# A change to a kernel

A Trainium2 kernel in raw Bass. Each change is traced through the code before it is run; then its result is given, and at the end why.

## The inputs

From the reference program:

~~~python
kernel_name = 'mk_adj_ffn_d1_adj_r2_e8e964'
~~~

The reference program's inputs, by name, type and shape:

~~~text
x: float32 [32, 256, 128]
adj: float32 [32, 256, 256]
nodemask: float32 [32, 256]
L0_gnn_W: float32 [128, 128]
L0_gnn_b: float32 [128]
L0_gnn_a1: float32 [128]
L0_gnn_a2: float32 [128]
L0_gnn_att_b: float32 []
L0_ffn_gate_w: float32 [128, 16]
L0_ffn_gate_b: float32 [16]
L0_ffn_w1: float32 [16, 128, 256]
L0_ffn_b1: float32 [16, 256]
L0_ffn_w2: float32 [16, 256, 128]
L0_ffn_b2: float32 [16, 128]
L0_ffn_gamma: float32 [128]
L0_ffn_beta: float32 [128]
~~~

## The kernel

This version passes the check below. Parts that the changes do not touch are left out, as marked.

~~~python
from contextlib import ExitStack
import concourse.bass as bass
from concourse import mybir
F32 = mybir.dt.float32
BF16 = mybir.dt.bfloat16
I32 = mybir.dt.int32
U32 = mybir.dt.uint32
ALU = mybir.AluOpType
ACT = mybir.ActivationFunctionType
AX = mybir.AxisListType.X
P = 128
D = 128
GRAPHS, NODES = 32, 256
TPG = NODES // P
PAIRS = GRAPHS // 2
RSQRT_BITS = 0x5F3759DF
GUESS_BITS = RSQRT_BITS - (1 << 30) - (1 << 22)
TPP = 2 * TPG
TILES = GRAPHS * TPG
TOKENS = GRAPHS * NODES
XCHUNKS = ((0, 4), (4, 8)) + tuple((lo, lo + 8) for lo in range(8, TILES, 8))
EARLY_X = 3
TPX = max(hi - lo for lo, hi in XCHUNKS)
EXPERTS, HID, TOPK = 16, 256, 2
assert EXPERTS == PAIRS
FC = HID // P
BT = 256
TPB = BT // P
ITEMS = TOKENS * TOPK
FULL = (ITEMS - EXPERTS * (BT - 1)) // BT + 1
TAILS = (ITEMS - FULL * BT) // P + EXPERTS - 1
UNITS = FULL + TAILS
AHEAD = FULL - TAILS
ORDER = tuple(range(AHEAD)) + tuple(b for i in range(TAILS) for b in (AHEAD + i, FULL + i))
IN_RING = 11
RING = 4
OUT_RING = 8
CAP = TOKENS + P
PAD_ROW = EXPERTS * CAP
RES, TO, WEIGHT = D, 2 * D, 2 * D + 1
RW = 2 * D + 2
HA = D + 2
GT = 4
GROUPS = TILES // GT
CRING = 4
GOT_RING = 6
STORE_LAG = 3
CBANKS = 4
DVE_FROM = 1
LOOP_FROM, LOOP_TO = 4, PAIRS - 2
SCATTERS = TPP * TOPK
EPS = 1e-5
def begun(turn, ago=1):
    return not isinstance(turn, int) or turn >= ago
def tiles_of(u):
    return TPB if ORDER[u] < FULL else 1
def sent(u, ring):
    return sum(tiles_of(v) for v in range(u % ring, u + 1, ring))
def valid(pair):
    return not isinstance(pair, int) or 0 <= pair < PAIRS
def build(nc, x, adj, nodemask, gnn_w, gnn_b, gnn_a1, gnn_a2, att_b, gate_w, gate_b, w1, w2, b1, b2, gamma, beta, out):
    ctx = ExitStack()
    with ctx:
        def sb(name, shape, dt=F32):
            return ctx.enter_context(nc.sbuf_tensor(name, shape, dt))
        def sem(name):
            return ctx.enter_context(nc.semaphore(name))
        sorted_x = nc.dram_tensor("sorted_x", (PAD_ROW + P, RW), F32, kind="Internal").ap()
        token_y = nc.dram_tensor("token_y", (TOKENS * TOPK, D), F32, kind="Internal").ap()
        ident_aug = sb("ident_aug", [P, HA])
        ident = ident_aug[:, 0:P]
        before = sb("before", [P, P], BF16)
# ... lines 73 to 81 left out
        eps_t = sb("eps_t", [P, 1])
# ... lines 83 to 89 left out
        w_aug = sb("w_aug", [P, HA])
        u1_bc = sb("u1_bc", [P, P])
        h_bias = sb("h_bias", [1, HA])
        att_b_sb = sb("att_b_sb", [1, 1])
# ... lines 94 to 97 left out
        gamma_bc = sb("gamma_bc", [P, D])
# ... lines 99 to 101 left out
        xmid = sb("xmid", [P, TILES, D])
# ... lines 103 to 109 left out
        xnT = sb("xnT", [P, TPP * P])
        h_sb = sb("h_sb", [P, 2, 2, TPG, HA])
# ... lines 112 to 145 left out
        w2_sb = sb("w2_sb", [P, EXPERTS, FC * D])
        w1_sb = sb("w1_sb", [P, IN_RING, HID])
        b1_sb = sb("b1_sb", [P, FC, EXPERTS])
        b2_bc = sb("b2_bc", [P, EXPERTS, D])
        xbT = sb("xbT", [P, RING, BT])
        hid = sb("hid", [P, RING, FC, BT])
        yb = sb("yb", [P, OUT_RING, TPB, D])
        got = sb("got", [P, GOT_RING, GT, TOPK, D])
        st3 = sb("st3", [P, CRING, GT, 6])
        mv3 = sb("mv3", [P, CRING, GT, 2])
        rs3 = sb("rs3", [P, CRING, 3, GT])
        z = sb("z", [P, CRING, GT, D])
        res = sb("res", [P, CRING, GT, D])
        psum = ctx.enter_context(nc.psum_tensor("psum", [P, 8, 512], F32))
        xT_ps, adjT_ps, h_ps, s1_ps, agg_ps, route_ps = (
            psum[:, 0, :], psum[:, 1:3, :], psum[:, 3, :], psum[:, 4, :], psum[:, 5:7, :], psum[:, 7, :])
        agg_v = agg_ps[:, :, 0:TPG * (D + 1)].rearrange("p g (t c) -> p g t c", c=D + 1)
        h_v = h_ps[:, 0:TPG * HA].rearrange("p (t c) -> p t c", c=HA)
        gate_v = route_ps[:, 0:TPP * EXPERTS].rearrange("p (t e) -> p t e", e=EXPERTS)
        rank_v = route_ps[:, TPP * EXPERTS:2 * TPP * EXPERTS].rearrange("p (t e) -> p t e", e=EXPERTS)
        total_v = route_ps[:, 2 * TPP * EXPERTS:(2 * TPP + 1) * EXPERTS]
        weights_in, consts_in, late_in, w2_in = (
            sem("weights_in"), sem("consts_in"), sem("late_in"), sem("w2_in"))
        const_done, gate_ready = sem("const_done"), sem("gate_ready")
        pool_step, dve_step = sem("pool_step"), sem("dve_step")
        setup_pe, setup_dve = sem("setup_pe"), sem("setup_dve")
# ... lines 172 to 175 left out
        adjT_g, h_g, s1_done, h_sb_g, sig_g, att_g = (
            sem("adjT_g"), sem("h_g"), sem("s1_done"), sem("h_sb_g"), sem("sig_g"), sem("att_g"))
# ... lines 178 to 190 left out
        yb_out = [sem(f"yb_out{q}") for q in range(OUT_RING)]
        b1_in, b2_in = sem("b1_in"), sem("b2_in")
        got_in = [sem(f"got_in{q}") for q in range(GOT_RING)]
        summed, y_done, std_done, shift_done, z_done, scaled, res_done = (
            sem("summed"), sem("y_done"), sem("std_done"), sem("shift_done"), sem("z_done"), sem("scaled"), sem("res_done"))
        dve_added = sem("dve_added")
        res_out = [sem(f"res_out{q}") for q in range(CRING)]
        pool_passed, dve_passed, sp_passed = sem("pool_passed"), sem("dve_passed"), sem("sp_passed")
        def free_after(i, slot):
            return 16 * SCATTERS * ((i - slot) // 2)
# ... lines 201 to 205 left out
        def load_x(engine, c):
            lo, hi = XCHUNKS[c]
            engine.dma_start(xmid[:, lo:hi, :].rearrange("p (g t) c -> p g (t c)", t=TPG), x_v[:, lo // TPG:hi // TPG, :]).then_inc(x_in[c], 16)
        def load_w1(engine, u):
            e = engine.value_load(tab[0:1, P + ORDER[u]:P + ORDER[u] + 1], min_val=0, max_val=EXPERTS - 1)
            engine.dma_start(w1_sb[:, u % IN_RING, :], w1[bass.ds(e, 1), :, :].rearrange("a p c -> p (a c)")
                             ).then_inc(w1_in[u % IN_RING], 16)
        @block.sync
        def _(sp):
            for dst, src in ((w_raw[:, :], gnn_w), (vec[:, 0:1], gnn_a1.rearrange("(p a) -> p a", a=1)),
                             (vec[:, 1:2], gnn_a2.rearrange("(p a) -> p a", a=1)),
                             (vec[:, 2:3], gnn_b.rearrange("(p a) -> p a", a=1)),
                             (h_bias[:, 0:D], gnn_b.rearrange("(a c) -> a c", a=1)),
                             (att_b_sb[:, :], att_b.rearrange("(a c) -> a c", a=1))):
                sp.dma_start(dst, src).then_inc(weights_in, 16)
            sp.dma_start(mask_rows[:, :], nodemask).then_inc(consts_in, 16)
            def load_adj(i):
                for p in range(2):
                    if begun(i):
                        sp.wait_ge(adjT_g, 2 * i + p - 1)
                    sp.dma_start(adj_in[:, p, :, :].rearrange("p t n -> p (t n)"), adj_v[2 * i + p, :, :]).then_inc(adj_in_s[p], 16)
            def load_w2(e):
                sp.dma_start(w2_sb[:, bass.ds(e, 1), :], w2[bass.ds(e, 1), :, :].rearrange("a p c -> p a c")
                             ).then_inc(w2_in, 16)
            load_adj(0)
            for dst, src in ((gate_w_sb[:, :], gate_w), (gate_last[:, :], gate_w[D - 1, :].partition_broadcast(P)),
                             (gate_b_bc[:, :], gate_b.partition_broadcast(P)),
                             (gamma_bc[:, :], gamma.partition_broadcast(P)),
                             (beta_bc[:, :], beta.partition_broadcast(P))):
                sp.dma_start(dst, src).then_inc(late_in, 16)
            for c in range(EARLY_X, len(XCHUNKS)):
                load_x(sp, c)
            load_w2(0)
            with sp.Fori(1, PAIRS) as i:
                load_adj(i)
                load_w2(i)
            sp.dma_start(b1_sb[:, :, :], b1).then_inc(b1_in, 16)
            sp.dma_start(b2_bc[:, :, :], b2.partition_broadcast(P)).then_inc(b2_in, 16)
            sp.dma_start(sorted_x[PAD_ROW:PAD_ROW + P, :], pad_rows[:, :]).then_inc(filled, 16)
            sp.wait_ge(fill_done, 1)
            for e in range(0, EXPERTS, 2):
                row = sp.value_load(fill_row[0:1, e:e + 1], min_val=0, max_val=PAD_ROW - P)
                sp.dma_start(sorted_x[bass.ds(row, P), :], pad_rows[:, :]).then_inc(filled, 16)
            sp.wait_ge(table_done, 1)
            def load_unit(u):
                q, n = u % IN_RING, tiles_of(u)
                row = sp.value_load(tab[0:1, ORDER[u]:ORDER[u] + 1], min_val=0, max_val=PAD_ROW + P - n * P)
                if u >= IN_RING:
                    v = u - IN_RING
                    sp.wait_ge(yb_out[v % OUT_RING], 16 * sent(v, OUT_RING))
                    sp.sem_inc(sp_passed, 1)
                sp.dma_start(xb[:, q, 0:n, :], sorted_x[bass.ds(row, n * P), :].rearrange("(p t) c -> p t c", t=n)
                             ).then_inc(unit_in[q], 16)
# ... lines 259 to 269 left out
            def load_group(g):
                q = g % GOT_RING
                if g >= GOT_RING:
                    sp.wait_ge(summed, g - GOT_RING + 1)
                sp.dma_start(got[:, q, :, :, :].rearrange("p (g t) k c -> p g (t k c)", t=TPG),
                             token_v[:, g * GT // TPG:(g + 1) * GT // TPG, :]).then_inc(got_in[q], 16)
# ... lines 276 to 280 left out
        def _(pool):
# ... lines 282 to 315 left out
            def scatter(slot):
                for t in range(TPP):
                    for k in range(TOPK):
                        pool.indirect_dma_start(
                            sorted_x, bass.IndirectOffsetOnAxis(ap=rows[:, slot, t, k:k + 1], axis=0),
                            xrow[:, slot, k, t, :], None).then_inc(scattered[slot], 16)
            def turn(i, slot):
                pool.wait_ge(xrow_done, i + 1)
                pool.wait_ge(rows_done, i + 1)
                pool.sem_inc(pool_passed, 1)
                scatter(slot)
# ... lines 327 to 331 left out
            def send(u):
                q, h = u % IN_RING, u % OUT_RING
                pool.wait_ge(yb_done, u + 1)
                pool.sem_inc(pool_passed, 1)
                for t in range(tiles_of(u)):
                    pool.indirect_dma_start(
                        token_y, bass.IndirectOffsetOnAxis(ap=xb[:, q, t, TO:TO + 1].bitcast(I32), axis=0),
                        yb[:, h, t, :], None, bounds_check=ITEMS - 1, oob_is_err=False).then_inc(yb_out[h], 16)
            for u in range(UNITS):
                send(u)
            def finish(i):
                q = i % CRING
                pool.wait_ge(z_done, i + 1)
                g.tensor_tensor(z[:, q, :, :], z[:, q, :, :], gamma_bc[:, None, :].broadcast_to([P, GT, D]), ALU.mult
                                ).then_inc(scaled, 1)
                if i >= CRING:
                    pool.wait_ge(res_out[q], 16 * (i // CRING))
                pool.wait_ge(scaled, i + 1)
                g.tensor_tensor(res[:, q, 0:DVE_FROM, :], z[:, q, 0:DVE_FROM, :],
                                xmid[:, i * GT:i * GT + DVE_FROM, :], ALU.add).then_inc(res_done, 1)
            for i in range(GROUPS):
                finish(i)
        @block.scalar
        def _(act):
# ... lines 356 to 366 left out
            def transposed2(i):
                act.wait_ge(x2T_done, i + 1)
                if begun(i):
                    act.wait_ge(gate_done, i)
                act.copy(xn2T[0:D - 1, :], xT_ps[0:D - 1, :]).then_inc(x2T_copied, 1)
            def keep(i, slot):
                if begun(i, 2):
                    act.wait_ge(scattered[slot], free_after(i, slot))
                act.copy(xrow[:, slot, :, :, TO].bitcast(I32), result_row[:, :, bass.ds(i * TPP, TPP)])
                act.copy(xrow[:, slot, 1, :, 0:D], xn2[:, :, :])
                act.copy(xrow[:, slot, 0, :, 0:2 * D].rearrange("p t (a c) -> p t a c", c=D),
                         xn2[:, :, None, :].broadcast_to([P, TPP, 2, D])).then_inc(x_kept, 1)
            def weigh(i, slot):
                act.wait_ge(chosen_done, i + 1)
                for k in range(TOPK):
                    last = act.activation(xrow[:, slot, k, :, WEIGHT], lead[:, :], ACT.Sigmoid, scale=1.0 - 2.0 * k)
                last.then_inc(xrow_done, 1)
            def transposed(i):
                act.wait_ge(xT_done, i + 1)
                if begun(i):
                    act.wait_ge(h_g, 2 * i)
                act.copy(xnT[0:D - 1, :], xT_ps[0:D - 1, :]).then_inc(xT_copied, 1)
            def keep_h(i, p, slot):
                act.wait_ge(h_g, 2 * i + p + 1)
                if begun(i, 2):
                    act.wait_ge(agg_g, 2 * i + p - 3)
                act.copy(h_sb[:, slot, p, :, :], h_v).then_inc(h_sb_g, 1)
            def sigmoids(i, slot):
                act.wait_ge(s1_done, i + 1)
                for p in range(2):
                    act.wait_ge(h_sb_g, 2 * i + p + 1)
                    if begun(i):
                        act.wait_ge(att_g, 2 * i + p - 1)
                    for t in range(TPG):
                        last = act.activation(sig[:, p, t, :], s1_ps[:, p * NODES:(p + 1) * NODES], ACT.Sigmoid,
                                              bias=h_sb[:, slot, p, t, HA - 1:HA])
                    last.then_inc(sig_g, 1)
# ... lines 404 to 412 left out
            def turn(m, slot):
                if valid(m + 1):
                    keep_h(m + 1, 0, 1 - slot)
                if valid(m - 2):
                    transposed2(m - 2)
                if valid(m + 2):
                    norm1(m + 2)
                if valid(m + 1):
                    keep_h(m + 1, 1, 1 - slot)
                    sigmoids(m + 1, 1 - slot)
                if valid(m + 2):
                    transposed(m + 2)
                if valid(m - 2):
                    keep(m - 2, slot)
                if valid(m - 1):
                    norm2(m - 1)
                if valid(m - 2):
                    weigh(m - 2, slot)
# ... lines 431 to 445 left out
            def relu(u):
                n = tiles_of(u) * P
                e = bass.ds(act.value_load(tab[0:1, P + ORDER[u]:P + ORDER[u] + 1], min_val=0, max_val=EXPERTS - 1), 1)
                act.wait_ge(l1_done, u + 1)
                if u >= RING:
                    act.wait_ge(l2_done, u - RING + 1)
                for c in range(FC):
                    last = act.activation(hid[:, u % RING, c, 0:n], psum[:, 2 + u % 2, c * BT:c * BT + n], ACT.Relu,
                                          bias=b1_sb[:, c, e])
                last.then_inc(hid_done, 1)
# ... lines 456 to 458 left out
                relu(u)
                if u + IN_RING < UNITS:
                    load_w1(act, u + IN_RING)
            def deviation(g):
                q = g % CRING
                act.wait_ge(y_done, g + 1)
                act.activation(rs3[:, q, 0, :], mv3[:, q, :, 1], ACT.Sqrt, bias=eps_t[:, :]).then_inc(std_done, 1)
            def normalise(g):
                q = g % CRING
                act.wait_ge(shift_done, g + 1)
                if g >= CRING:
                    act.wait_ge(res_done, g - CRING + 1)
                    act.wait_ge(dve_added, g - CRING + 1)
                for t in range(GT):
                    last = act.activation(z[:, q, t, :], psum[:, g % CBANKS, t * D:(t + 1) * D], ACT.Identity,
                                          bias=rs3[:, q, 2, t:t + 1], scale=rs3[:, q, 1, t:t + 1])
                last.then_inc(z_done, 1)
            def store_group(g):
                q = g % CRING
                act.wait_ge(res_done, g + 1)
                act.wait_ge(dve_added, g + 1)
                act.dma_start(out_v[:, g * GT // TPG:(g + 1) * GT // TPG, :],
                              res[:, q, :, :].rearrange("p (g t) c -> p g (t c)", t=TPG)).then_inc(res_out[q], 16)
            act.activation(warm[:, :], eps_t[:, :], ACT.Sqrt)
            for g in range(GROUPS):
                deviation(g)
                if g >= STORE_LAG:
                    store_group(g - STORE_LAG)
                normalise(g)
            for g in range(GROUPS - STORE_LAG, GROUPS):
                store_group(g)
        @block.vector
        def _(dve):
            v = nc.vector
            steps = [0]
            def step(instruction):
                instruction.then_inc(dve_step, 1)
                steps[0] = steps[0] + 1
                return steps[0]
            def setup_weights():
                dve.wait_ge(weights_in, 16 * 6)
                v.tensor_copy(a1_bc[:, :], vec[:, 0:1].broadcast_to([P, P])).then_inc(setup_dve, 1)
                v.tensor_tensor(vec[:, 3:4], vec[:, 0:1], vec[:, 1:2], ALU.add).then_inc(setup_dve, 1)
                v.tensor_scalar(w_less[:, :], w_raw[:, :], w_raw[:, D - 1:D], None, ALU.subtract).then_inc(setup_dve, 1)
                v.memset(h_bias[:, D:D + 1], 1.0).then_inc(setup_dve, 1)
                v.memset(e_last[:, 0:P - 1], 0.0).then_inc(setup_dve, 1)
                v.memset(e_last[:, P - 1:P], 1.0).then_inc(setup_dve, 1)
                dve.wait_ge(const_done, 16)
                v.tensor_copy(ident_aug[:, D + 1:D + 2], vec[:, 1:2]).then_inc(setup_dve, 1)
                step(v.tensor_copy(count[:, :], first_row[:, :]))
            def setup_projection():
                dve.wait_ge(setup_pe, 1)
                v.tensor_tensor(h_bias[:, D + 1:D + 2], psum[0:1, 3, 0:1], att_b_sb[:, :], ALU.add
                                ).then_inc(setup_dve, 1)
                dve.wait_ge(setup_pe, 2)
                n = step(v.tensor_copy(mask_t[:, :].rearrange("p (g t) -> p t g", t=TPG),
                                       psum[:, 1, 0:TILES].rearrange("p (t g) -> p t g", t=TPG)))
                v.tensor_copy(u1_bc[:, :], psum[:, 2, 0:P]).then_inc(setup_dve, 1)
                dve.wait_ge(setup_pe, 3)
                v.tensor_copy(w_aug[:, :], psum[:, 0, 0:HA]).then_inc(setup_dve, 1)
                dve.wait_ge(dve_step, n)
                step(v.tensor_tensor(mask_sq[:, :], mask_t[:, :], mask_t[:, :], ALU.mult))
            def setup_gate():
                dve.wait_ge(late_in, 16 * 5)
                n = step(v.tensor_tensor(gate_aug[:, 0, :], gate_w_sb[:, :], gate_last[:, :], ALU.subtract))
                dve.wait_ge(dve_step, n)
                v.scalar_tensor_tensor(out=gate_aug[:, 1, :], in0=gate_b_bc[:, :], scalar=ident[:, D - 1:D],
                                       in1=gate_aug[:, 0, :], op0=ALU.mult, op1=ALU.add).then_inc(gate_ready, 1)
            def stats_of(c):
                lo, hi = XCHUNKS[c]
# ... lines 529 to 546 left out
            def by_graph(cols, i):
                return cols[:, bass.ds(i * TPP, TPP)].rearrange("p (g t) -> p g t", t=TPG)
            def row_numbers(i):
                dve.wait_ge(rank_done, i + 1)
                return step(v.tensor_tensor(row_of[:, :, :], rank_v, count[:, None, :].broadcast_to([P, TPP, EXPERTS]),
                                            ALU.add))
            def pick(n):
                dve.wait_ge(dve_step, n)
                v.tensor_tensor(count[:, :], count[:, :], total_v, ALU.add).then_inc(ranks_used, 1)
                return step(v.tensor_tensor(picked[:, :, :, :], onehot[:, :, :, :],
                                            row_of[:, :, None, :].broadcast_to([P, TPP, TOPK, EXPERTS]), ALU.mult))
            def place(i, slot, n):
                if begun(i, 2):
                    dve.wait_ge(scattered[slot], free_after(i, slot))
                dve.wait_ge(dve_step, n)
                with nc.allow_low_precision(reason="whole numbers below 2**24 are summed in float32, then stored as int32"):
                    v.tensor_reduce(rows[:, slot, :, :], picked[:, :, :, :], axis=AX, op=ALU.add).then_inc(rows_done, 1)
# ... lines 564 to 615 left out
            def half_bits(n):
                dve.wait_ge(dve_step, n)
                return step(v.tensor_scalar(bits[:, 0, :], var_eps[:, :].bitcast(I32), 1, None, ALU.arith_shift_right))
            def first_guess(n):
                dve.wait_ge(dve_step, n)
                return step(v.tensor_scalar(bits[:, 1, :], bits[:, 0, :], -1.0, float(GUESS_BITS), ALU.mult, ALU.add))
            guesses = [bits[:, 1, :].bitcast(F32), newton[:, 2, :], newton[:, 3, :], rs2[:, 0, :]]
            def square(k, n):
                dve.wait_ge(dve_step, n)
                return step(v.tensor_tensor(newton[:, 0, :], guesses[k], guesses[k], ALU.mult))
            def times_variance(n):
                dve.wait_ge(dve_step, n)
                return step(v.tensor_tensor(newton[:, 1, :], newton[:, 0, :], var_eps[:, :], ALU.mult))
            def better_guess(k, n):
                dve.wait_ge(dve_step, n)
                return step(v.scalar_tensor_tensor(out=guesses[k + 1], in0=newton[:, 1, :], scalar=1.5, in1=guesses[k],
                                                   op0=ALU.add, op1=ALU.mult))
            def shift2(n):
                dve.wait_ge(dve_step, n)
                v.scalar_tensor_tensor(out=rs2[:, 1, :], in0=mv2[:, :, 0], scalar=-1.0, in1=rs2[:, 0, :],
                                       op0=ALU.mult, op1=ALU.mult).then_inc(rstd2_done, 1)
            def largest(i):
                dve.wait_ge(gate_done, i + 1)
                dve.sem_inc(dve_passed, 1)
                for t in range(TPP):
                    n = step(v.max(m8[:, t, :], gate_v[:, t, :]))
                return n
# ... lines 643 to 651 left out
            def one_hot(n):
                dve.wait_ge(dve_step, n)
                return step(v.tensor_tensor(
                    onehot[:, :, :, :],
                    i8[:, :, 0:TOPK].rearrange("p t (k a) -> p t k a", a=1).broadcast_to([P, TPP, TOPK, EXPERTS]),
                    iota_e[:, None, None, :].broadcast_to([P, TPP, TOPK, EXPERTS]), ALU.is_equal))
            def choose(n):
                dve.wait_ge(dve_step, n)
                v.tensor_tensor(chosen[:, :, :], onehot[:, :, 0, :], onehot[:, :, 1, :], ALU.add).then_inc(chosen_done, 1)
# ... lines 661 to 688 left out
            def turn(m, slot):
                residual_and_place(m, 1 - slot)
                norm_and_route(m, variance_and_attention(m))
# ... lines 692 to 784 left out
            def unit_x(u):
                n = tiles_of(u) * P
                dve.wait_ge(xbT_ps_done, u + 1)
                if u >= RING:
                    dve.wait_ge(l1_done, u - RING + 1)
                v.tensor_copy(xbT[:, u % RING, 0:n], psum[:, u % 2, 0:n]).then_inc(xbT_done, 1)
            def unit_y(u):
                q, h, n = u % IN_RING, u % OUT_RING, tiles_of(u)
                e = bass.ds(dve.value_load(tab[0:1, P + ORDER[u]:P + ORDER[u] + 1], min_val=0, max_val=EXPERTS - 1), 1)
                if u >= OUT_RING:
                    dve.wait_ge(yb_out[h], 16 * sent(u - OUT_RING, OUT_RING))
                dve.wait_ge(l2_done, u + 1)
                s = step(v.tensor_tensor(
                    yb[:, h, 0:n, :], psum[:, 4 + u % 2, 0:n * D].rearrange("p (t c) -> p t c", c=D),
                    b2_bc[:, e, :].broadcast_to([P, n, D]), ALU.add))
                dve.wait_ge(dve_step, s)
                for t in range(n):
                    last = v.scalar_tensor_tensor(out=yb[:, h, t, :], in0=yb[:, h, t, :],
                                                  scalar=xb[:, q, t, WEIGHT:WEIGHT + 1],
                                                  in1=xb[:, q, t, RES:RES + D], op0=ALU.mult, op1=ALU.add)
                last.then_inc(yb_done, 1)
            def add_beta(k):
                tiles = xmid[:, bass.ds(k * GT, GT), :]
                v.tensor_tensor(tiles, tiles, beta_bc[:, None, :].broadcast_to([P, GT, D]), ALU.add)
            dve.wait_ge(table_done, 1)
            dve.wait_ge(b2_in, 16)
            for u in range(UNITS + 2):
                if u < UNITS:
                    unit_x(u)
                if u >= 2:
                    unit_y(u - 2)
                if u % 3 == 2 and u // 3 < GROUPS:
                    add_beta(u // 3)
            def stats(g):
                dve.wait_ge(summed, g + 1)
                dve.sem_inc(dve_passed, 1)
                for t in range(GT):
                    n = step(v.bn_stats(st3[:, g % CRING, t, :], psum[:, g % CBANKS, t * D:(t + 1) * D]))
                return n
            def aggregate(g, n):
                dve.wait_ge(dve_step, n)
                for t in range(GT):
                    last = v.bn_aggr(mv3[:, g % CRING, t, :], st3[:, g % CRING, t, :])
                last.then_inc(y_done, 1)
            def shift(g):
                q = g % CRING
                dve.wait_ge(std_done, g + 1)
                n = step(v.reciprocal(rs3[:, q, 1, :], rs3[:, q, 0, :]))
                dve.wait_ge(dve_step, n)
                for t in range(GT):
                    last = v.tensor_scalar(rs3[:, q, 2, t:t + 1], mv3[:, q, t, 0:1], rs3[:, q, 1, t:t + 1], -1.0,
                                           ALU.mult, ALU.mult)
                last.then_inc(shift_done, 1)
            def finish(g):
                q = g % CRING
                dve.wait_ge(scaled, g + 1)
                if g >= CRING:
                    dve.wait_ge(res_out[q], 16 * (g // CRING))
                v.tensor_tensor(res[:, q, DVE_FROM:GT, :], z[:, q, DVE_FROM:GT, :],
                                xmid[:, g * GT + DVE_FROM:(g + 1) * GT, :], ALU.add).then_inc(dve_added, 1)
            for g in range(GROUPS + 2):
                if g < GROUPS:
                    n = stats(g)
                if 1 <= g <= GROUPS:
                    shift(g - 1)
                if g < GROUPS:
                    aggregate(g, n)
                if g >= 2:
                    finish(g - 2)
        @block.tensor
        def _(pe):
            mm, tr = nc.tensor.matmul, nc.tensor.transpose
            pe.wait_ge(const_done, 16)
            pe.wait_ge(setup_dve, 7)
            mm(psum[0:1, 3, 0:1], vec[:, 2:3], vec[:, 3:4], start=True, stop=True).then_inc(setup_pe, 1)
            mm(psum[:, 2, 0:P], w_less[:, :], a1_bc[:, :], start=True, stop=True)
            pe.wait_ge(consts_in, 16)
            for t in range(TPG):
                last = tr(psum[:, 1, t * GRAPHS:(t + 1) * GRAPHS], mask_rows[:, :].rearrange("g (p t) -> g p t", t=TPG)[:, :, t],
                          ident[0:GRAPHS, 0:GRAPHS])
            last.then_inc(setup_pe, 1)
            mm(psum[:, 0, 0:HA], w_less[:, :], ident_aug[:, :], start=True, stop=False)
            pe.wait_ge(setup_dve, 8)
            mm(psum[:, 0, 0:HA], e_last[:, :], h_bias[:, :], start=False, stop=True).then_inc(setup_pe, 1)
            pe.wait_ge(setup_dve, 10)
            def transpose_x(i):
                pe.wait_ge(xn_done, i + 1)
                if begun(i, 4):
                    pe.wait_ge(x2T_copied, i - 3)
                for t in range(TPP):
                    last = tr(xT_ps[:, t * P:(t + 1) * P], xn[:, t, :], ident[:, :])
                last.then_inc(xT_done, 1)
            def transpose_adj(i):
                for p in range(2):
                    pe.wait_ge(adj_in_s[p], 16 * (i + 1))
                    if begun(i):
                        pe.wait_ge(att_g, 2 * i + p - 1)
                    for jt in range(TPG):
                        for it in range(TPG):
                            last = tr(adjT_ps[:, p, jt * NODES + it * P:jt * NODES + (it + 1) * P],
                                      adj_in[:, p, it, :].rearrange("p (j u) -> p j u", u=TPG)[:, :, jt], ident[:, :])
                    last.then_inc(adjT_g, 1)
            def project(i, p):
                if p == 0:
                    pe.wait_ge(xT_copied, i + 1)
                if begun(i) or p:
                    pe.wait_ge(h_sb_g, 2 * i + p)
                for t in range(TPG):
                    c = (p * TPG + t) * P
                    last = mm(h_v[:, t, :], xnT[:, c:c + P], w_aug[:, :], start=True, stop=True)
                last.then_inc(h_g, 1)
            def project_s1(i):
                if begun(i):
                    pe.wait_ge(sig_g, 2 * i)
                mm(s1_ps, u1_bc[:, :], xnT[:, :], start=True, stop=True).then_inc(s1_done, 1)
            def aggregate(i, slot):
                if begun(i):
                    pe.wait_ge(xmid_done, i)
                for p in range(2):
                    pe.wait_ge(h_sb_g, 2 * i + p + 1)
                    pe.wait_ge(att_g, 2 * i + p + 1)
                    for it in range(TPG):
                        for jt in range(TPG):
                            last = mm(agg_v[:, p, it, :], att[:, p, jt, it * P:(it + 1) * P], h_sb[:, slot, p, jt, 0:D + 1],
                                      start=(jt == 0), stop=(jt == TPG - 1))
                    last.then_inc(agg_g, 1)
            def transpose_x2(i, fronts):
                pe.wait_ge(xn2_done, i + 1)
                pe.wait_ge(xT_copied, fronts)
                for t in range(TPP):
                    last = tr(xT_ps[:, t * P:(t + 1) * P], xn2[:, t, :], ident[:, :])
                last.then_inc(x2T_done, 1)
            def gate(i):
                if not begun(i):
                    pe.wait_ge(gate_ready, 1)
                pe.wait_ge(x2T_copied, i + 1)
                if begun(i):
                    pe.wait_ge(ranks_used, i)
                for t in range(TPP):
                    last = mm(gate_v[:, t, :], xn2T[:, t * P:(t + 1) * P], gate_aug[:, 1, :], start=True, stop=True)
                last.then_inc(gate_done, 1)
# ... lines 926 to 933 left out
                last.then_inc(rank_done, 1)
            def turn(m, slot):
                if valid(m + 1):
                    project(m + 1, 0)
                if valid(m) and begun(m):
                    transpose_adj(m)
                if valid(m - 3):
                    rank(m - 3)
                if valid(m - 2):
                    transpose_x2(m - 2, m + 2 if not isinstance(m, int) else min(m + 2, PAIRS))
                if valid(m + 1):
                    project_s1(m + 1)
                    project(m + 1, 1)
                if valid(m - 2):
                    gate(m - 2)
                if valid(m + 2):
                    transpose_x(m + 2)
                if valid(m):
                    aggregate(m, slot)
# ... lines 953 to 965 left out
            def turn_x(u):
                q = u % IN_RING
                pe.wait_ge(unit_in[q], 16 * (u // IN_RING + 1))
                if u >= 2:
                    pe.wait_ge(xbT_done, u - 1)
                for t in range(tiles_of(u)):
                    last = tr(psum[:, u % 2, t * P:(t + 1) * P], xb[:, q, t, 0:D], ident[:, :])
                last.then_inc(xbT_ps_done, 1)
# ... lines 974 to 993 left out
                last.then_inc(l2_done, 1)
            def expert_of(u):
                return bass.ds(pe.value_load(tab[0:1, P + ORDER[u]:P + ORDER[u] + 1], min_val=0, max_val=EXPERTS - 1), 1)
            pe.wait_ge(w2_in, 16 * EXPERTS)
            e1 = e2 = None
            for u in range(UNITS + 2):
                e0 = expert_of(u) if u < UNITS else None
# ... lines 1001 to 1007 left out
            def add_pair(g):
                q, bank = g % GOT_RING, g % CBANKS
                pe.wait_ge(got_in[q], 16 * (g // GOT_RING + 1))
                if g >= CBANKS:
                    pe.wait_ge(z_done, g - CBANKS + 1)
                y_v = psum[:, bank, :].rearrange("p (t c) -> p t c", c=D)
                mm(y_v, ident[:, :], got[:, q, :, 0, :], start=True, stop=False)
                mm(y_v, ident[:, :], got[:, q, :, 1, :], start=False, stop=True).then_inc(summed, 1)
            for g in range(GROUPS):
                add_pair(g)
def kernel(x, adj, nodemask, L0_gnn_W, L0_gnn_b, L0_gnn_a1, L0_gnn_a2, L0_gnn_att_b, L0_ffn_gate_w, L0_ffn_gate_b,
           L0_ffn_w1, L0_ffn_b1, L0_ffn_w2, L0_ffn_b2, L0_ffn_gamma, L0_ffn_beta):
    import numpy as np
    import concourse.bacc as bacc
    from concourse.bass_utils import run_bass_kernel_spmd
    w1, w2 = np.asarray(L0_ffn_w1), np.asarray(L0_ffn_w2)
    w2 = w2.reshape(EXPERTS, FC, P, D).transpose(0, 2, 1, 3).reshape(EXPERTS, P, FC * D)
    b1 = np.asarray(L0_ffn_b1).reshape(EXPERTS, FC, P).transpose(2, 1, 0)
    arrays = dict(
        x=x, adj=adj, nodemask=nodemask, gnn_w=L0_gnn_W, gnn_b=L0_gnn_b, gnn_a1=L0_gnn_a1, gnn_a2=L0_gnn_a2,
        att_b=np.asarray(L0_gnn_att_b).reshape(1), gate_w=L0_ffn_gate_w, gate_b=L0_ffn_gate_b, w1=w1, w2=w2,
        b1=b1, b2=np.asarray(L0_ffn_b2),
        gamma=L0_ffn_gamma, beta=L0_ffn_beta)
    arrays = {f"{name}_dram": np.ascontiguousarray(a) for name, a in arrays.items()}
    nc = bacc.Bacc("TRN2", target_bir_lowering=False, num_devices=1)
    args = [nc.dram_tensor(name, a.shape, F32, kind="ExternalInput").ap() for name, a in arrays.items()]
    out = nc.dram_tensor("out_dram", (GRAPHS, NODES, D), F32, kind="ExternalOutput").ap()
# ... lines 1035 to 1037 left out
~~~

## The check

Each version is built for the chip and then run in the instruction-level simulator with its race detector on. The run must end, and the outputs must be finite and agree with the reference within bounds. A version can fail by a data race, a semaphore race, a deadlock, NaN or inf, wrong values, a read of memory that it has not written, or a refusal by the build. The simulator fills memory that was never written with NaN and refuses most reads of bytes that still belong to an earlier tile.

## Change 1, to the kernel above

~~~diff
--- before.py
+++ after.py
@@ -40,13 +40,13 @@
 RES, TO, WEIGHT = D, 2 * D, 2 * D + 1
 RW = 2 * D + 2
 HA = D + 2
+W2_AT = TPG * HA
 GT = 4
 GROUPS = TILES // GT
 CRING = 4
 GOT_RING = 6
 STORE_LAG = 3
 CBANKS = 4
-DVE_FROM = 1
 LOOP_FROM, LOOP_TO = 4, PAIRS - 2
 SCATTERS = TPP * TOPK
 EPS = 1e-5
@@ -66,6 +66,7 @@
         def sem(name):
             return ctx.enter_context(nc.semaphore(name))
         sorted_x = nc.dram_tensor("sorted_x", (PAD_ROW + P, RW), F32, kind="Internal").ap()
+        b2_even = nc.dram_tensor("b2_even", (EXPERTS, D), F32, kind="Internal").ap()
         token_y = nc.dram_tensor("token_y", (TOKENS * TOPK, D), F32, kind="Internal").ap()
         ident_aug = sb("ident_aug", [P, HA])
         ident = ident_aug[:, 0:P]
@@ -150,12 +151,14 @@
         xbT = sb("xbT", [P, RING, BT])
         hid = sb("hid", [P, RING, FC, BT])
         yb = sb("yb", [P, OUT_RING, TPB, D])
+        w2_raw = w1_sb[:, 0:2, :]
+        centre = hid[:, 0, 0, 0:P]
+        b2_raw = hid[:, 1, 0, 0:EXPERTS]
+        b2_less = hid[0:EXPERTS, 2, 0, 0:D]
         got = sb("got", [P, GOT_RING, GT, TOPK, D])
-        st3 = sb("st3", [P, CRING, GT, 6])
-        mv3 = sb("mv3", [P, CRING, GT, 2])
+        squares = sb("squares", [P, 2, GT, D])
         rs3 = sb("rs3", [P, CRING, 3, GT])
         z = sb("z", [P, CRING, GT, D])
-        res = sb("res", [P, CRING, GT, D])
         psum = ctx.enter_context(nc.psum_tensor("psum", [P, 8, 512], F32))
         xT_ps, adjT_ps, h_ps, s1_ps, agg_ps, route_ps = (
             psum[:, 0, :], psum[:, 1:3, :], psum[:, 3, :], psum[:, 4, :], psum[:, 5:7, :], psum[:, 7, :])
@@ -164,8 +167,9 @@
         gate_v = route_ps[:, 0:TPP * EXPERTS].rearrange("p (t e) -> p t e", e=EXPERTS)
         rank_v = route_ps[:, TPP * EXPERTS:2 * TPP * EXPERTS].rearrange("p (t e) -> p t e", e=EXPERTS)
         total_v = route_ps[:, 2 * TPP * EXPERTS:(2 * TPP + 1) * EXPERTS]
-        weights_in, consts_in, late_in, w2_in = (
-            sem("weights_in"), sem("consts_in"), sem("late_in"), sem("w2_in"))
+        weights_in, consts_in, late_in = sem("weights_in"), sem("consts_in"), sem("late_in")
+        w2_in = [sem(f"w2_in{p}") for p in range(2)]
+        b2_ready, b2_kept = sem("b2_ready"), sem("b2_kept")
         const_done, gate_ready = sem("const_done"), sem("gate_ready")
         pool_step, dve_step = sem("pool_step"), sem("dve_step")
         setup_pe, setup_dve = sem("setup_pe"), sem("setup_dve")
@@ -191,9 +195,8 @@
         yb_out = [sem(f"yb_out{q}") for q in range(OUT_RING)]
         b1_in, b2_in = sem("b1_in"), sem("b2_in")
         got_in = [sem(f"got_in{q}") for q in range(GOT_RING)]
-        summed, y_done, std_done, shift_done, z_done, scaled, res_done = (
-            sem("summed"), sem("y_done"), sem("std_done"), sem("shift_done"), sem("z_done"), sem("scaled"), sem("res_done"))
-        dve_added = sem("dve_added")
+        summed, squared, square_sums, std_done, z_done, res_done = (
+            sem("summed"), sem("squared"), sem("square_sums"), sem("std_done"), sem("z_done"), sem("res_done"))
         res_out = [sem(f"res_out{q}") for q in range(CRING)]
         pool_passed, dve_passed, sp_passed = sem("pool_passed"), sem("dve_passed"), sem("sp_passed")
         def free_after(i, slot):
@@ -216,7 +219,7 @@
                              (vec[:, 1:2], gnn_a2.rearrange("(p a) -> p a", a=1)),
                              (vec[:, 2:3], gnn_b.rearrange("(p a) -> p a", a=1)),
                              (h_bias[:, 0:D], gnn_b.rearrange("(a c) -> a c", a=1)),
-                             (att_b_sb[:, :], att_b.rearrange("(a c) -> a c", a=1))):
+                             (att_b_sb[:, :], att_b.rearrange("(a c) -> a c", a=1)), (b2_raw, b2)):
                 sp.dma_start(dst, src).then_inc(weights_in, 16)
             sp.dma_start(mask_rows[:, :], nodemask).then_inc(consts_in, 16)
             def load_adj(i):
@@ -224,23 +227,33 @@
                     if begun(i):
                         sp.wait_ge(adjT_g, 2 * i + p - 1)
                     sp.dma_start(adj_in[:, p, :, :].rearrange("p t n -> p (t n)"), adj_v[2 * i + p, :, :]).then_inc(adj_in_s[p], 16)
-            def load_w2(e):
-                sp.dma_start(w2_sb[:, bass.ds(e, 1), :], w2[bass.ds(e, 1), :, :].rearrange("a p c -> p a c")
-                             ).then_inc(w2_in, 16)
+            def load_w2(e, slot):
+                if begun(e, 2):
+                    sp.wait_ge(h_g, 2 * e - 2)
+                sp.dma_start(w2_raw[:, slot, :], w2[bass.ds(e, 1), :, :].rearrange("a p c -> p (a c)")
+                             ).then_inc(w2_in[slot], 16)
             load_adj(0)
             for dst, src in ((gate_w_sb[:, :], gate_w), (gate_last[:, :], gate_w[D - 1, :].partition_broadcast(P)),
                              (gate_b_bc[:, :], gate_b.partition_broadcast(P)),
                              (gamma_bc[:, :], gamma.partition_broadcast(P)),
                              (beta_bc[:, :], beta.partition_broadcast(P))):
                 sp.dma_start(dst, src).then_inc(late_in, 16)
-            for c in range(EARLY_X, len(XCHUNKS)):
+            for c in range(EARLY_X, EARLY_X + 2):
                 load_x(sp, c)
-            load_w2(0)
-            with sp.Fori(1, PAIRS) as i:
-                load_adj(i)
-                load_w2(i)
+            for e in range(2):
+                load_w2(e, e)
+            for c in range(EARLY_X + 2, len(XCHUNKS)):
+                load_x(sp, c)
+            sp.wait_ge(b2_ready, 1)
+            sp.dma_start(b2_even, b2_less).then_inc(b2_kept, 16)
+            with sp.Fori(1, PAIRS // 2) as j:
+                for s in range(2):
+                    load_w2(2 * j + s, s)
+                    load_adj(2 * j + s - 1)
+            load_adj(PAIRS - 1)
             sp.dma_start(b1_sb[:, :, :], b1).then_inc(b1_in, 16)
-            sp.dma_start(b2_bc[:, :, :], b2.partition_broadcast(P)).then_inc(b2_in, 16)
+            sp.wait_ge(b2_kept, 16)
+            sp.dma_start(b2_bc[:, :, :], b2_even.partition_broadcast(P)).then_inc(b2_in, 16)
             sp.dma_start(sorted_x[PAD_ROW:PAD_ROW + P, :], pad_rows[:, :]).then_inc(filled, 16)
             sp.wait_ge(fill_done, 1)
             for e in range(0, EXPERTS, 2):
@@ -340,15 +353,9 @@
             for u in range(UNITS):
                 send(u)
             def finish(i):
-                q = i % CRING
                 pool.wait_ge(z_done, i + 1)
-                g.tensor_tensor(z[:, q, :, :], z[:, q, :, :], gamma_bc[:, None, :].broadcast_to([P, GT, D]), ALU.mult
-                                ).then_inc(scaled, 1)
-                if i >= CRING:
-                    pool.wait_ge(res_out[q], 16 * (i // CRING))
-                pool.wait_ge(scaled, i + 1)
-                g.tensor_tensor(res[:, q, 0:DVE_FROM, :], z[:, q, 0:DVE_FROM, :],
-                                xmid[:, i * GT:i * GT + DVE_FROM, :], ALU.add).then_inc(res_done, 1)
+                tiles = z[:, i % CRING, :, :]
+                g.tensor_tensor(tiles, tiles, xmid[:, i * GT:(i + 1) * GT, :], ALU.add).then_inc(res_done, 1)
             for i in range(GROUPS):
                 finish(i)
         @block.scalar
@@ -390,7 +397,9 @@
                 act.wait_ge(h_g, 2 * i + p + 1)
                 if begun(i, 2):
                     act.wait_ge(agg_g, 2 * i + p - 3)
-                act.copy(h_sb[:, slot, p, :, :], h_v).then_inc(h_sb_g, 1)
+                act.copy(h_sb[:, slot, p, :, :], h_v)
+                act.copy(w2_sb[:, bass.ds(i, 1), p * D:(p + 1) * D].rearrange("p a c -> p (a c)"), h_ps[:, W2_AT:W2_AT + D]
+                         ).then_inc(h_sb_g, 1)
             def sigmoids(i, slot):
                 act.wait_ge(s1_done, i + 1)
                 for p in range(2):
@@ -459,33 +468,30 @@
                 relu(u)
                 if u + IN_RING < UNITS:
                     load_w1(act, u + IN_RING)
+            def square(g):
+                act.wait_ge(summed, g + 1)
+                if g >= 2:
+                    act.wait_ge(square_sums, g - 1)
+                act.activation(squares[:, g % 2, :, :].rearrange("p t c -> p (t c)"), psum[:, g % CBANKS, :], ACT.Square
+                               ).then_inc(squared, 1)
             def deviation(g):
                 q = g % CRING
-                act.wait_ge(y_done, g + 1)
-                act.activation(rs3[:, q, 0, :], mv3[:, q, :, 1], ACT.Sqrt, bias=eps_t[:, :]).then_inc(std_done, 1)
-            def normalise(g):
-                q = g % CRING
-                act.wait_ge(shift_done, g + 1)
-                if g >= CRING:
-                    act.wait_ge(res_done, g - CRING + 1)
-                    act.wait_ge(dve_added, g - CRING + 1)
-                for t in range(GT):
-                    last = act.activation(z[:, q, t, :], psum[:, g % CBANKS, t * D:(t + 1) * D], ACT.Identity,
-                                          bias=rs3[:, q, 2, t:t + 1], scale=rs3[:, q, 1, t:t + 1])
-                last.then_inc(z_done, 1)
+                act.wait_ge(square_sums, g + 1)
+                act.activation(rs3[:, q, 1, :], rs3[:, q, 0, :], ACT.Sqrt, bias=eps_t[:, :], scale=1.0 / D).then_inc(std_done, 1)
             def store_group(g):
                 q = g % CRING
                 act.wait_ge(res_done, g + 1)
-                act.wait_ge(dve_added, g + 1)
                 act.dma_start(out_v[:, g * GT // TPG:(g + 1) * GT // TPG, :],
-                              res[:, q, :, :].rearrange("p (g t) c -> p g (t c)", t=TPG)).then_inc(res_out[q], 16)
+                              z[:, q, :, :].rearrange("p (g t) c -> p g (t c)", t=TPG)).then_inc(res_out[q], 16)
             act.activation(warm[:, :], eps_t[:, :], ACT.Sqrt)
-            for g in range(GROUPS):
-                deviation(g)
+            for g in range(GROUPS + 1):
+                if g < GROUPS:
+                    square(g)
+                if g:
+                    deviation(g - 1)
                 if g >= STORE_LAG:
                     store_group(g - STORE_LAG)
-                normalise(g)
-            for g in range(GROUPS - STORE_LAG, GROUPS):
+            for g in range(GROUPS + 1 - STORE_LAG, GROUPS):
                 store_group(g)
         @block.vector
         def _(dve):
@@ -496,7 +502,7 @@
                 steps[0] = steps[0] + 1
                 return steps[0]
             def setup_weights():
-                dve.wait_ge(weights_in, 16 * 6)
+                dve.wait_ge(weights_in, 16 * 7)
                 v.tensor_copy(a1_bc[:, :], vec[:, 0:1].broadcast_to([P, P])).then_inc(setup_dve, 1)
                 v.tensor_tensor(vec[:, 3:4], vec[:, 0:1], vec[:, 1:2], ALU.add).then_inc(setup_dve, 1)
                 v.tensor_scalar(w_less[:, :], w_raw[:, :], w_raw[:, D - 1:D], None, ALU.subtract).then_inc(setup_dve, 1)
@@ -505,6 +511,7 @@
                 v.memset(e_last[:, P - 1:P], 1.0).then_inc(setup_dve, 1)
                 dve.wait_ge(const_done, 16)
                 v.tensor_copy(ident_aug[:, D + 1:D + 2], vec[:, 1:2]).then_inc(setup_dve, 1)
+                v.tensor_scalar(centre, ident[:, :], -1.0 / D, None, ALU.add).then_inc(setup_dve, 1)
                 step(v.tensor_copy(count[:, :], first_row[:, :]))
             def setup_projection():
                 dve.wait_ge(setup_pe, 1)
@@ -518,6 +525,8 @@
                 v.tensor_copy(w_aug[:, :], psum[:, 0, 0:HA]).then_inc(setup_dve, 1)
                 dve.wait_ge(dve_step, n)
                 step(v.tensor_tensor(mask_sq[:, :], mask_t[:, :], mask_t[:, :], ALU.mult))
+                dve.wait_ge(setup_pe, 4)
+                v.tensor_copy(b2_less, psum[0:EXPERTS, 7, 0:D]).then_inc(b2_ready, 1)
             def setup_gate():
                 dve.wait_ge(late_in, 16 * 5)
                 n = step(v.tensor_tensor(gate_aug[:, 0, :], gate_w_sb[:, :], gate_last[:, :], ALU.subtract))
@@ -815,47 +824,32 @@
                     unit_y(u - 2)
                 if u % 3 == 2 and u // 3 < GROUPS:
                     add_beta(u // 3)
-            def stats(g):
-                dve.wait_ge(summed, g + 1)
-                dve.sem_inc(dve_passed, 1)
-                for t in range(GT):
-                    n = step(v.bn_stats(st3[:, g % CRING, t, :], psum[:, g % CBANKS, t * D:(t + 1) * D]))
-                return n
-            def aggregate(g, n):
-                dve.wait_ge(dve_step, n)
-                for t in range(GT):
-                    last = v.bn_aggr(mv3[:, g % CRING, t, :], st3[:, g % CRING, t, :])
-                last.then_inc(y_done, 1)
-            def shift(g):
+            def add_squares(g):
+                dve.wait_ge(squared, g + 1)
+                if g >= CRING:
+                    dve.wait_ge(std_done, g - CRING + 1)
+                v.tensor_reduce(rs3[:, g % CRING, 0, :], squares[:, g % 2, :, :], axis=AX, op=ALU.add).then_inc(square_sums, 1)
+            def scale(g):
                 q = g % CRING
                 dve.wait_ge(std_done, g + 1)
-                n = step(v.reciprocal(rs3[:, q, 1, :], rs3[:, q, 0, :]))
-                dve.wait_ge(dve_step, n)
-                for t in range(GT):
-                    last = v.tensor_scalar(rs3[:, q, 2, t:t + 1], mv3[:, q, t, 0:1], rs3[:, q, 1, t:t + 1], -1.0,
-                                           ALU.mult, ALU.mult)
-                last.then_inc(shift_done, 1)
-            def finish(g):
-                q = g % CRING
-                dve.wait_ge(scaled, g + 1)
+                n = step(v.reciprocal(rs3[:, q, 2, :], rs3[:, q, 1, :]))
+                dve.wait_ge(dve_step, n)
                 if g >= CRING:
                     dve.wait_ge(res_out[q], 16 * (g // CRING))
-                v.tensor_tensor(res[:, q, DVE_FROM:GT, :], z[:, q, DVE_FROM:GT, :],
-                                xmid[:, g * GT + DVE_FROM:(g + 1) * GT, :], ALU.add).then_inc(dve_added, 1)
-            for g in range(GROUPS + 2):
+                for t in range(GT):
+                    last = v.scalar_tensor_tensor(out=z[:, q, t, :], in0=psum[:, g % CBANKS, t * D:(t + 1) * D],
+                                                  scalar=rs3[:, q, 2, t:t + 1], in1=gamma_bc[:, :], op0=ALU.mult, op1=ALU.mult)
+                last.then_inc(z_done, 1)
+            for g in range(GROUPS + 1):
                 if g < GROUPS:
-                    n = stats(g)
-                if 1 <= g <= GROUPS:
-                    shift(g - 1)
-                if g < GROUPS:
-                    aggregate(g, n)
-                if g >= 2:
-                    finish(g - 2)
+                    add_squares(g)
+                if g:
+                    scale(g - 1)
         @block.tensor
         def _(pe):
             mm, tr = nc.tensor.matmul, nc.tensor.transpose
             pe.wait_ge(const_done, 16)
-            pe.wait_ge(setup_dve, 7)
+            pe.wait_ge(setup_dve, 8)
             mm(psum[0:1, 3, 0:1], vec[:, 2:3], vec[:, 3:4], start=True, stop=True).then_inc(setup_pe, 1)
             mm(psum[:, 2, 0:P], w_less[:, :], a1_bc[:, :], start=True, stop=True)
             pe.wait_ge(consts_in, 16)
@@ -864,9 +858,10 @@
                           ident[0:GRAPHS, 0:GRAPHS])
             last.then_inc(setup_pe, 1)
             mm(psum[:, 0, 0:HA], w_less[:, :], ident_aug[:, :], start=True, stop=False)
-            pe.wait_ge(setup_dve, 8)
+            pe.wait_ge(setup_dve, 9)
             mm(psum[:, 0, 0:HA], e_last[:, :], h_bias[:, :], start=False, stop=True).then_inc(setup_pe, 1)
-            pe.wait_ge(setup_dve, 10)
+            mm(psum[0:EXPERTS, 7, 0:D], b2_raw, centre, start=True, stop=True).then_inc(setup_pe, 1)
+            pe.wait_ge(setup_dve, 11)
             def transpose_x(i):
                 pe.wait_ge(xn_done, i + 1)
                 if begun(i, 4):
@@ -884,15 +879,17 @@
                             last = tr(adjT_ps[:, p, jt * NODES + it * P:jt * NODES + (it + 1) * P],
                                       adj_in[:, p, it, :].rearrange("p (j u) -> p j u", u=TPG)[:, :, jt], ident[:, :])
                     last.then_inc(adjT_g, 1)
-            def project(i, p):
+            def project(i, p, slot):
                 if p == 0:
                     pe.wait_ge(xT_copied, i + 1)
                 if begun(i) or p:
                     pe.wait_ge(h_sb_g, 2 * i + p)
                 for t in range(TPG):
                     c = (p * TPG + t) * P
-                    last = mm(h_v[:, t, :], xnT[:, c:c + P], w_aug[:, :], start=True, stop=True)
-                last.then_inc(h_g, 1)
+                    mm(h_v[:, t, :], xnT[:, c:c + P], w_aug[:, :], start=True, stop=True)
+                if p == 0:
+                    pe.wait_ge(w2_in[slot], 16 * ((i - slot) // 2 + 1))
+                mm(h_ps[:, W2_AT:W2_AT + D], w2_raw[:, slot, p * P:(p + 1) * P], centre, start=True, stop=True).then_inc(h_g, 1)
             def project_s1(i):
                 if begun(i):
                     pe.wait_ge(sig_g, 2 * i)
@@ -934,7 +931,7 @@
                 last.then_inc(rank_done, 1)
             def turn(m, slot):
                 if valid(m + 1):
-                    project(m + 1, 0)
+                    project(m + 1, 0, 1 - slot)
                 if valid(m) and begun(m):
                     transpose_adj(m)
                 if valid(m - 3):
@@ -943,7 +940,7 @@
                     transpose_x2(m - 2, m + 2 if not isinstance(m, int) else min(m + 2, PAIRS))
                 if valid(m + 1):
                     project_s1(m + 1)
-                    project(m + 1, 1)
+                    project(m + 1, 1, 1 - slot)
                 if valid(m - 2):
                     gate(m - 2)
                 if valid(m + 2):
@@ -994,7 +991,7 @@
                 last.then_inc(l2_done, 1)
             def expert_of(u):
                 return bass.ds(pe.value_load(tab[0:1, P + ORDER[u]:P + ORDER[u] + 1], min_val=0, max_val=EXPERTS - 1), 1)
-            pe.wait_ge(w2_in, 16 * EXPERTS)
+            pe.wait_ge(h_sb_g, 2 * PAIRS)
             e1 = e2 = None
             for u in range(UNITS + 2):
                 e0 = expert_of(u) if u < UNITS else None
@@ -1021,12 +1018,12 @@
     import concourse.bacc as bacc
     from concourse.bass_utils import run_bass_kernel_spmd
     w1, w2 = np.asarray(L0_ffn_w1), np.asarray(L0_ffn_w2)
-    w2 = w2.reshape(EXPERTS, FC, P, D).transpose(0, 2, 1, 3).reshape(EXPERTS, P, FC * D)
+    w2 = w2.transpose(0, 2, 1)
     b1 = np.asarray(L0_ffn_b1).reshape(EXPERTS, FC, P).transpose(2, 1, 0)
     arrays = dict(
         x=x, adj=adj, nodemask=nodemask, gnn_w=L0_gnn_W, gnn_b=L0_gnn_b, gnn_a1=L0_gnn_a1, gnn_a2=L0_gnn_a2,
         att_b=np.asarray(L0_gnn_att_b).reshape(1), gate_w=L0_ffn_gate_w, gate_b=L0_ffn_gate_b, w1=w1, w2=w2,
-        b1=b1, b2=np.asarray(L0_ffn_b2),
+        b1=b1, b2=np.asarray(L0_ffn_b2).T,
         gamma=L0_ffn_gamma, beta=L0_ffn_beta)
     arrays = {f"{name}_dram": np.ascontiguousarray(a) for name, a in arrays.items()}
     nc = bacc.Bacc("TRN2", target_bir_lowering=False, num_devices=1)
~~~

### Trace

1. Hunks in order.
   - `W2_AT = TPG * HA` = 260 is added and `DVE_FROM` goes.
   - DRAM `b2_even` is added.
   - `w2_raw` aliases `w1_sb` slots 0 and 1. `centre`, `b2_raw` and `b2_less` alias `hid` slots 0, 1 and 2.
   - `squares` is added; `st3`, `mv3` and `res` go.
   - `w2_in` becomes two semaphores, `b2_ready` and `b2_kept` are new, and the tail semaphores are renamed.
   - SP loads `b2_raw`, double-buffers w2, and writes and then broadcasts `b2_even`.
   - Pool `finish` becomes one add.
   - ACT `keep_h` gains a copy from bank 3 to `w2_sb`; the ACT tail is `square`, `deviation`, `store_group`.
   - DVE setup gains `centre` and `b2_less`; its tail is `add_squares`, `scale`.
   - PE gains a b2 matmul in bank 7 and one w2 matmul per `project`.
   - The host transposes w2 and b2.

2. Arithmetic. Is dropping the mean valid? `w2_raw` is [d, 256] from `w2.transpose(0, 2, 1)`. The matmul takes lhsT `w2_raw[:, slot, p*P:(p+1)*P]` and rhs `centre` = I − 1/D, giving out[h, d'] = w2[h, d'] − the row mean. It goes to `w2_sb[:, i, p*D:(p+1)*D]`, the old FC layout. b2.T is [128, 16], so lhsT `b2_raw` gives a centred [16, 128]. The residual is `xn2`, whose zero feature sum the gate already relies on (`gate_w_sb - gate_last`, with only rows 0:D-1 of `xn2T` copied). The weight multiplies a centred value, so each summed row has mean zero up to rounding. The mean of squares is therefore the variance, and `scale=1.0 / D` with bias eps gives the deviation. Then z = y·rstd·gamma, plus xmid, which already had beta added. The formula matches.

3. Setup counts. DVE increments `setup_dve` at a1_bc 1, vec 2, w_less 3, memsets 4 to 6, ident column 7, `centre` 8, h_bias 9, u1_bc 10, w_aug 11. PE waits 8, 9 and 11, each one above before, which agrees. Seven DMAs count on `weights_in`, and the wait is 16 * 7. The b2 matmul follows PE's waits for 8 and 9, which cover both `b2_raw` (through DVE's wait) and `centre`. `setup_pe` reaches 4, DVE waits 4, and PE's third increment needs only h_bias, made after count 1. No cycle.

4. Does bank 7 get overwritten before DVE copies it? `gate(0)` waits `x2T_copied` 1, which rests on the whole first pair passing through DVE and ACT. DVE is a strict FIFO according to the Trainium skill's TensorE page, and the copy sits in DVE setup. The call order there is left out, but pair work needs `setup_dve` 11 from the same function. PE's matmul and DVE's read are joined by `setup_pe` 4. Ordered.

5. The b2 trip through DRAM. SP waits `b2_ready` 1, stores `b2_less`, waits `b2_kept` 16, then broadcasts. The DMA page says a dependent DMA needs the full count of the earlier one; that wait is there. DVE waits `b2_in` 16 before `unit_x`.

6. `hid` aliases. Can `relu` overwrite them while still in use? `relu(0)` needs l1_done, which PE gives after program-ordered projections and `pe.wait_ge(h_sb_g, 2 * PAIRS)`, so `centre` is no longer read. `relu(2)` overwrites `b2_less`; its input chain passes DVE's `b2_in` wait, which follows `b2_kept` on SP. Closed for slot 1 as well, since `setup_pe` 4 ended its read.

7. `w2_raw` reuse. `load_w2(e)` waits `h_g` 2e−2, and the pair e−2 ends at 2(e−2)+2 = 2e−2. For e=2 that is 2, for e=9 it is 16, for e=15 it is 28. The increment now sits on the w2 matmul itself, so both slot reads are complete. PE waits `w2_in[slot]` at 16*((i−slot)//2+1): i=0 gives 16, i=2 gives 32, i=15 gives 128. Only one DMA per semaphore is in flight, because h_g implies that PE consumed the previous count. Slot is 1−slot of turn m, as `keep_h` uses on ACT; the calls to PE `turn` are left out.
   Later `load_w1` overwrites slots 0 and 1. It reads `tab`, made only after all routing, and ACT has by then passed `act.wait_ge(h_g, 2 * i + p + 1)` = 32. Ordered.

8. SP deadlock? The order is w2(0), w2(1), then w2(e), adj(e−1) for e=2..15, then adj(15). w2(2) waits h_g 2, which needs no adjacency beyond the first. w2(3) waits 4, from turn 0. w2(4) waits 6: project(2,1) in turn 1 follows transpose_adj(1), and adj(1) is already issued. adj(e−1) waits transpose_adj(e−2), in turn e−2 behind project(e−1,0), whose w2(e−1) is issued. The last trip, j=7, issues w2 14 and 15 and adj 13 and 14; adj 15 follows. All pairs are covered. `b2_ready` comes after every x load is issued, so setup does not depend on anything behind it.

9. Bank 3. Columns 260 to 388 fit in 512. Each matmul is a complete group with start=True, so the cleared bits of the PSUM page's zero region harm no open accumulation. Can PE write while ACT does its second copy? `h_sb_g` is now on that second copy, and `project` waits 2i+p, so both reads are finished. Readers of `h_sb` wait on the same later increment, behind the first copy on a FIFO engine. All of `w2_sb` is complete at h_sb_g = 32.

10. Tail, ACT and DVE. `square(g)` waits summed, and for g≥2 waits `square_sums` g−1, the reduce of g−2, which frees the squares slot. `add_squares(g)` for g≥4 waits std_done g−3, so deviation(g−4) has read row 0. `deviation(g)` overwrites row 1 after square_sums g+1, which follows reciprocal(g−4) in DVE order. The reciprocal result is guarded by `dve_step`, as the VectorE page's read-after-write warning requires. In `scale`, one tensor input is PSUM and the other SBUF, within the one-PSUM-input rule.
   `gamma_bc` arrived under DVE's `late_in` 16*5 wait.

11. z and bank reuse. scale(4) waits `res_out[0]` 16, store 0 complete, and store waited for Pool's res_done. scale(15) waits res_out[3] 48. Pool waits z_done, so it follows DVE's `add_beta` writes. PE `add_pair(g)` waits z_done g−3; that also follows ACT's square through squared and std_done. ACT and DVE reads of one bank are thus separated by std_done.

12. Tail deadlock? At ACT trip g=8: square(8) needs summed 9, hence z_done 5, hence scale(4): std from trip 5, res_out[0] from store(0) at trip 3. store(5) in that trip needs scale(5), whose deviation was in trip 6 and whose store(1) was in trip 4. Trips reach g=16, storing 13; the last loop stores 14 and 15. It drains.

13. Removed items. `dve.sem_inc(dve_passed, 1)` in stats goes; no printed line waits on it. No printed use of `st3`, `mv3`, `res`, `scaled` or `dve_added` remains. SBUF shrinks: 4 KiB added per partition against 8 KiB for `res` alone. Square on ACT is a listed function.

14. Weighing. No fault follows from the printed lines. The riskiest access is the w2 staging in `w1_sb` slots through bank 3; `sp.wait_ge(h_g, 2 * e - 2)` and the moved `h_sb_g` increment close it. The remaining doubt lies in unseen call sites and in the mean-zero residual. The forecast is a pass.

Verdict before the run: it passes the check (chance of passing: 84 in 100).

### Result

The version passed the check. It also gave the right result on a Trainium2 chip.

## Why change 1 passed

A near version deadlocked:

~~~text
DeadlockException: Deadlock detected!
simulate(): machine quiescent with 12 timeline(s) still parked — deadlock:
  Core 0: PE waits for SP, SP waits for PE.
  The program has branches, so an instruction said to be still to come may never run.
  Core 0: PE is stuck at I-10567 (Matmult, kernel.py:892): w2_in0 (Sem103) is 16 and must be >= 32. SP I-113 (DMACopy, kernel.py:233) would add 16, but comes 6 instructions after I-14438, where SP is stuck.
[cut]
~~~

From that version to this one:

~~~diff
--- before.py
+++ after.py
@@ -247,9 +247,9 @@
             sp.wait_ge(b2_ready, 1)
             sp.dma_start(b2_even, b2_less).then_inc(b2_kept, 16)
-            load_adj(1)
             with sp.Fori(1, PAIRS // 2) as j:
                 for s in range(2):
-                    load_adj(2 * j + s)
                     load_w2(2 * j + s, s)
+                    load_adj(2 * j + s - 1)
+            load_adj(PAIRS - 1)
             sp.dma_start(b1_sb[:, :, :], b1).then_inc(b1_in, 16)
             sp.wait_ge(b2_kept, 16)
~~~

The easiest place to break was SP's order of w2 and adjacency loads, since SP blocks at each wait. PE's `turn(m)` runs `project(m + 1, 0, 1 - slot)` before `transpose_adj(m)`, so transposing pair m needs w2 of pair m+1.

The near version put `load_adj(2 * j + s)` ahead of `load_w2(2 * j + s, s)`. At j=1, s=0, `load_adj(2)` waits `adjT_g` for 3, which only `transpose_adj(1)` supplies. PE reaches that behind `project(2, 0)`, which waits `w2_in[0]` for 16*((2−0)//2+1) = 32. The w2 load that would raise it stood behind SP's wait. The message agrees: `w2_in0` is 16 and must be >= 32, and SP I-113 comes 6 instructions after I-14438. That I-14438 is the adjacency wait is likely; the message does not name its semaphore.

Here `load_w2(2 * j + s, s)` precedes `load_adj(2 * j + s - 1)`. w2(2) waits only `h_g` 2, given by pair 0; adj(1) follows, then w2(3) on `h_g` 4. Each adjacency wait thus finds the needed w2 already issued.

The deciding rule comes from the code: a load must not queue behind a wait whose supplier needs that load.

The trace in hindsight. The forecast was right. Step 8 decided it: adj(e−1) waits on `transpose_adj(e−2)`, which stands behind `project(e−1, 0)`, whose w2(e−1) is already issued. That is the very edge that the near version closes into a cycle. Step 4 rested partly on the left-out DVE setup call order, step 7 on left-out `turn` calls and on the unseen making of `tab`, and step 2 on left-out normalisation lines. The pass settles in the simulator the mean-zero residual, the bank 7 order and the slot parities; the chip run gave the right result too.

To carry over. When loads with waits are reordered on one issuing queue, follow each wait to its supplier through the consumer engine's program order, and check that every load that supplier needs is issued before that wait.
